# A change to a kernel

A Trainium2 kernel in raw Bass. Each change is traced through the code before it is run; then its result is given, and at the end why.

## The inputs

From the reference program:

~~~python
kernel_name = 'mk_vit_tower_postln_d1_tok_img256_r4_991035'
~~~

The reference program's inputs, by name, type and shape:

~~~text
x: float32 [16, 3, 128, 128]
L0_tok_conv_w: float32 [64, 3, 16, 16]
L0_tok_conv_b: float32 [64]
L0_tok_ln_w: float32 [64]
L0_tok_ln_b: float32 [64]
L0_tok_qkv_w: float32 [192, 64]
L0_tok_qkv_b: float32 [192]
L0_tok_proj_w: float32 [64, 64]
L0_tok_proj_b: float32 [64]
L0_tok_ff_w1: float32 [256, 64]
L0_tok_ff_b1: float32 [256]
L0_tok_ff_w2: float32 [64, 256]
L0_tok_ff_b2: float32 [64]
L0_attn_Wq: float32 [64, 64]
L0_attn_bq: float32 [64]
L0_attn_Wk: float32 [64, 64]
L0_attn_bk: float32 [64]
L0_attn_Wv: float32 [64, 64]
L0_attn_bv: float32 [64]
L0_attn_beta: float32 [2]
L0_ffn_ln1_w: float32 [64]
L0_ffn_ln2_w: float32 [64]
L0_ffn_wq: float32 [64, 64]
L0_ffn_wk: float32 [32, 64]
L0_ffn_wv: float32 [32, 64]
L0_ffn_wo: float32 [64, 64]
L0_ffn_router_w: float32 [8, 64]
L0_ffn_w1: float32 [8, 170, 64]
L0_ffn_w2: float32 [8, 64, 170]
L0_ffn_w3: float32 [8, 170, 64]
~~~

## The kernel

This version passes the check below. Parts that the changes do not touch are left out, as marked.

~~~python
import math
from contextlib import ExitStack
import concourse.bass as bass
from concourse import mybir
ALU = mybir.AluOpType
ACT = mybir.ActivationFunctionType
AX = mybir.AxisListType.X
F32 = mybir.dt.float32
F32R = mybir.dt.float32r
BF16 = mybir.dt.bfloat16
P = 128
B, C, IMG, PATCH = 16, 3, 128, 16
GRID = IMG // PATCH
N = GRID * GRID
D = 64
HALF = 64
COLS = B * N * D // P
HC = COLS // 2
KCH = C * PATCH * PATCH // P
W8 = B // 2
HEADS, HD = 8, 8
SLOTS = HEADS // 2
FF = 256
FH, FHD, FKV = 4, 16, 2
NE, HID = 8, 170
REST = HID - P
PER_REST = P // REST
RESTS = -(-NE // PER_REST)
CH = RESTS + NE
# ... lines 30 to 42 left out
PACK_C = dict(aq=P, ak=P, av=P, centring=P, abq=1, abk=1, abv=D, beta=2, cosines=2 * N,
              fq=P, fq_turned=P, fk=P, fk_turned=P, fv=2 * FKV * FHD, fo=P, router=NE, rope_cos=N, rope_sin=N,
# ... lines 45 to 56 left out
def build(nc, x0, x1, pack_a, pack_b, pack_c, pack_d, pack_e, out):
    with ExitStack() as ctx:
# ... lines 59 to 61 left out
        def sem(name):
            if name not in made:
                made[name] = ctx.enter_context(nc.semaphore(name))
            return made[name]
        idle_bf = sb("idle_bf", [P, 512], BF16)
        PS = ctx.enter_context(nc.psum_tensor("PS", [P, 8, 512], F32))
# ... lines 68 to 78 left out
        def c(name):
            return Cp[:, columns(PACK_C, name)]
# ... lines 81 to 104 left out
        h2 = sb("h2", [P, COLS])
# ... lines 106 to 111 left out
        top = sb("top", [P, 2, HEADS])
# ... lines 113 to 130 left out
        h4f = h0
        rope = shared_f[:, :].rearrange("q (k c) -> q k c", k=4)
        kr = sb("kr", [P, COLS])
        q3 = qf
        vo3 = sb("vo3", [P, 2, W8, FKV, 2, FHD + 1])
# ... lines 136 to 142 left out
        parts = sb("parts", [P, W8, 2, N])
# ... lines 144 to 148 left out
        small = {k: sb("r_" + k, [P, 8, NE]) for k in
                 ("logits", "shift", "silu_minus", "silu_plus", "over_plus", "minus_exp", "rank1", "below1", "others", "more", "rank2",
                  "below2", "below", "chosen", "weights")}
        few = {k: sb("r_" + k, [P, 8]) for k in
               ("top", "sum", "first_rank", "second", "second_rank", "total", "total_eps", "rtotal")}
# ... lines 154 to 174 left out
        def by_block(t, g):
            return half(t, g).rearrange("q (u s d) -> q u s d", u=2, s=2)
        ident_r = sb("ident_r", [P, P], F32R)
        bias_parts = sb("bias_parts", [P, 2, N], F32R)
        def tiles(t):
            return t[:, :].rearrange("q (t d) -> q t d", d=D)
        def half(t, g):
# ... lines 182 to 189 stand in the diff
        DOWN_BANKS = (4, 3, 0, 5, 4, 3, 0, 5)
        REST_SPREAD_BANKS = (0, 5, 2, 6, 1, 3)
        LOGITS_BANK = 4
        ROUTED_BANK = 7
        SPREAD_BANKS = (7, 1, 7, 1, 2, 6, 1, 6)
        FINAL_BANKS = (2, 6)
        REST_BANKS = (4, 7)
        HIGH_AFTER = 3
        PARTS_AT = 6
# ... lines 199 to 205 stand in the diff
        block = ctx.enter_context(nc.Block())
        @block.sync
        def _(sp):
            for n in range(KCH // 2):
# ... lines 210 to 217 left out
            rows = out.rearrange("(s u p) n d -> s (p n) u d", s=2, p=2)
            for g in range(2):
                sp.wait_ge(sem("out_normed"), g + 1)
                sp.dma_start(rows[0][:, 2 * g:2 * g + 2], tiles(out_sb).rearrange("q (u s) d -> q u s d", s=2)[:, 2 * g:2 * g + 2, 0])\
# ... lines 222 to 224 left out
        def _(pe):
            mm, tp = nc.tensor.matmul, nc.tensor.transpose
            ident = a("ident")
            def stay_awake(n, bank, cols=512):
                for _ in range(n):
                    mm(PS[:, bank, 0:cols], idle_bf[:, 0:P], idle_bf[:, 0:cols], start=True, stop=True)
            def conv_products(g, n):
                pe.wait_ge(sem(f"x_loaded{g}_{n}"), 16)
                piece = x1_sb if g else x0_sb
                for k in range(2):
                    for s in range(2):
                        m = mm(PS[HALF * s:HALF * s + HALF, 4 + g, 0:HC], x0_sb[:, n, PAIR + k * D:PAIR + (k + 1) * D],
# ... lines 237 to 240 left out
            def centre_embedding(g):
                pe.wait_ge(sem(f"emb_ready{g}"), 1)
                for u in (2 * g, 2 * g + 1):
                    t = mm(PS[:, CENTRED_BANKS[g], (u % 2) * P:(u % 2 + 1) * P], emb[:, u * P:(u + 1) * P], a("centring"),
# ... lines 245 to 267 left out
            def values(src, w, wide, bank, g):
                for u in (2 * g, 2 * g + 1):
                    at = (u % 2) * 2 * wide
                    t = mm(PS[:, bank, at:at + 2 * wide], src[:, u * P:(u + 1) * P], w, start=True, stop=True)
                return t
            def queries_keys1(g):
                (q_bank, q_at), (k_bank, k_at), _ = QKV_AT[g]
                pe.wait_ge(sem("f1_ready"), g + 1)
                mm(PS[:, q_bank, q_at:q_at + HC], b("wq"), half(f1, g), start=True, stop=True).then_inc(sem("q1_mm"), 1)
                mm(PS[:, k_bank, k_at:k_at + HC], b("wk"), half(f1, g), start=True, stop=True).then_inc(sem("k1_mm"), 1)
            def values1(g):
                values(f1, b("wv"), D, 4 + g, g).then_inc(sem("v1_mm"), 1)
# ... lines 280 to 300 left out
            def mix1(w):
# ... lines 302 to 305 left out
                wide = 2 * (HD + 1)
# ... lines 307 to 340 left out
            mm(PS[:, 2, 0:1], b("proj"), b("bv"), start=True, stop=True).then_inc(sem("proj_bv"), 1)
# ... lines 342 to 362 left out
            pe.wait_ge(sem("att1_probs"), W8 - 1)
# ... lines 364 to 380 left out
            def queries_keys2(g):
                pe.wait_ge(sem("h3_ready"), g + 1)
                mm(PS[:, QUERY2_BANK, 0:HC], c("aq"), half(h3, g), start=True, stop=True).then_inc(sem("q2_mm"), 1)
                mm(PS[:, KEY2_BANK, 0:HC], c("ak"), half(h3, g), start=True, stop=True).then_inc(sem("k2_mm"), 1)
# ... lines 385 to 398 left out
            def values2(g):
                for u in (2 * g, 2 * g + 1):
                    for s in range(2):
                        r = slice(HALF * s, HALF * s + HALF)
                        t = mm(PS[:, PAIR_BANKS[g] + s, (u % 2) * P:(u % 2 + 1) * P].rearrange("q (k d) -> q k d", k=2), h3[r, u * P:(u + 1) * P],
# ... lines 404 to 406 left out
            def mix2(g):
                pe.wait_ge(sem("v2_ready"), g + 1)
                pe.wait_ge(sem("att2_probs"), g + 1)
                for u in (2 * g, 2 * g + 1):
                    for s in range(2):
                        for p in range(2):
                            r = slice(HALF * p, HALF * p + HALF)
                            at = HC + (u % 2) * (D + 1)
                            t = mm(PS[r, PAIR_BANKS[g] + s, at:at + D + 1], p2[r, u, s * HALF:(s + 1) * HALF],
                                   v2[r, 2 * u + s, :], start=True, stop=True)
                t.then_inc(sem("att2_mixed"), 1)
            def open_scores3(i):
                mm(PS[:, 4 * (i // 2) + i % 2, :], ident_bf[:, :], causal_bf[:, :], start=True, stop=True, skip_group_check=True)
# ... lines 420 to 437 left out
            open_scores3(3)
            def turn_h4(g):
                pe.wait_ge(sem("h4n_ready"), g + 1)
# ... lines 441 to 461 stand in the diff
                for w in range(4 * g, 4 * g + 4):
                    for hg in range(2):
                        for s in range(2):
                            rows = slice(HALF * s + 32 * hg, HALF * s + 32 * hg + 32)
                            t = mm(PS[HALF * s:HALF * s + HALF, 4 * g + hg, (w % 4) * P:(w % 4 + 1) * P],
                                   q3[rows, w * N:(w + 1) * N], k3_heads[rows, w].rearrange("q h n -> q (h n)"),
                                   start=False, stop=True, skip_group_check=True)
                t.then_inc(sem("att3_scores"), 2)
            def turn3(i):
                if i >= 2:
                    pe.wait_ge(sem("att3_probs"), i - 1)
                pe.wait_ge(sem("att3_shifted"), i + 1)
                for n in range(4):
                    t = tp(PS[:, 2 + 4 * (i % 2), n * P:(n + 1) * P], shifted[:, i % 2, n * P:(n + 1) * P], ident)
# ... lines 476 to 483 stand in the diff
                    for s in range(2):
                        for p in range(2):
                            of, w = 2 * k + p, 4 * g + 2 * k + p
                            at = ((2 * k + s) * FKV + ch) * wide
                            t = mm(PS[HALF * p:HALF * p + HALF, 3 + 4 * g, at:at + wide],
                                   probs[:, i % 2, of * P + s * HALF:of * P + (s + 1) * HALF],
                                   vo3[:, p, (w // 2) * 2 + s, ch].rearrange("q e d -> q (e d)"), start=True, stop=True)
                t.then_inc(sem("att3_mixed"), 1)
            def open3(g):
                pe.wait_ge(sem("h4_split"), 2 * (g + 1))
                for n in range(2):
                    mm(PS[:, 4 * g, 0:HC], ident_r[:, :], xf[:, g, n], start=(n == 0), stop=(n == 1), skip_group_check=True)
            def output3(g):
                pe.wait_ge(sem("att3_ready"), g + 1)
                for u in (2 * g, 2 * g + 1):
                    t = mm(PS[:, 4 * g, (u % 2) * P:(u % 2 + 1) * P], attended3[:, u * P:(u + 1) * P], c("fo"),
                           start=False, stop=True, skip_group_check=True)
                t.then_inc(sem("fo_mm"), 1)
            def parts_to_features(g):
                pe.wait_ge(sem("parts_ready"), g + 1)
                for s in range(2):
                    for u in (2 * g, 2 * g + 1):
# ... lines 506 to 522 stand in the diff
            mix3(3)
            stay_awake(2, 1)
            parts_to_features(0)
            mixed_to_features("att3", 7, 1)
            def router_products():
                pe.wait_ge(sem("router_made"), 3)
                for t8 in range(8):
                    u, s = t8 // 2, t8 % 2
                    t = mm(PS[:, LOGITS_BANK, t8 * 2 * NE:(t8 + 1) * 2 * NE], xf[:, u // 2, s, (u % 2) * P:(u % 2 + 1) * P],
# ... lines 532 to 543 left out
            for n in range(2 * CH):
                g, ch = n // CH, n % CH
# ... lines 546 to 560 left out
                for v in range(2):
# ... lines 562 to 564 left out
                    mm(up, up_lo[:, at:at + P], moving, start=False, stop=True).then_inc(sem("up_mm"), 1)
            def expert_down(e, bank, tok):
                pe.wait_ge(sem("hh_ready"), CH + RESTS + e + 1)
                ch = RESTS + e
# ... lines 569 to 579 left out
            def spread_routes(e, group):
                rows = slice(4 * NE * group, 4 * NE * (group + 1))
                mm(PS[:, SPREAD_BANKS[e], :], pick[rows, e, :], route_rows[rows, :], start=True, stop=True)\
                    .then_inc(sem("routes_spread"), 1)
            def spread_rests(t, group):
                rows = slice(4 * NE * group, 4 * NE * (group + 1))
# ... lines 586 to 636 left out
        def _(act):
# ... lines 638 to 655 left out
            def squares0(g):
                act.wait_ge(sem("emb_centred"), g + 1)
                f(half(squares, g), PS[:, CENTRED_BANKS[g], 0:HC], ACT.Square).then_inc(sem("ln0_squared"), 1)
            act.wait_ge(sem("pack_a_loaded"), 16)
            act.wait_ge(sem("conv_summed"), 1)
            f(half(emb, 0), PS[:, 4, 0:HC], ACT.Identity, bias=a("conv_b")).then_inc(sem("emb_ready0"), 1)
# ... lines 662 to 668 left out
            f(half(f1, 0), PS[:, FFN1_BANKS[0], 0:HC], ACT.Identity, bias=b("ff2_b")).then_inc(sem("f1_ready"), 1)
# ... lines 670 to 679 left out
            def values1(g):
                act.wait_ge(sem("v1_mm"), g + 1)
                src = PS[HALF:P, 4 + g, 0:HC].rearrange("q (t c e d) -> q t c e d", t=4, c=4, e=2)
# ... lines 683 to 692 left out
            f(half(f1, 1), PS[:, FFN1_BANKS[1], 0:HC], ACT.Identity, bias=b("ff2_b")).then_inc(sem("f1_ready"), 1)
            scale1 = float(HD) ** -0.5
            def attended_copy1(g):
                act.wait_ge(sem("att1_back"), g + 1)
                f(half(attended, g), PS[:, g, 0:HC], ACT.Copy).then_inc(sem("att1_ready"), 1)
            for w in range(W8):
# ... lines 699 to 708 left out
                if w == W8 - 2:
# ... lines 710 to 715 left out
            for g in range(2):
                act.wait_ge(sem("q2_mm"), g + 1)
                f(half(q2, g), PS[:, QUERY2_BANK, 0:HC], ACT.Identity, scale=float(D) ** -0.5, bias=q2_bias[:, :])\
# ... lines 719 to 726 left out
            for g in range(2):
                act.wait_ge(sem("ln1_in"), g + 1)
                f(half(squares, g), half(sum2, g), ACT.Square).then_inc(sem("ln1_squared"), 1)
# ... lines 730 to 733 left out
            for g in range(2):
                act.wait_ge(sem("h4_turned"), g + 1)
                f(half(h4f, g), PS[:, 3 + 4 * g, 0:HC], ACT.Copy, scale=c("ln1")).then_inc(sem("h4f_ready"), 1)
                if g == 0:
                    bring_table(ACT.Exp)
            for g in range(2):
                act.wait_ge(sem("kr_ready"), g + 1)
                for h in range(2):
                    t = f(k3_heads[:, 4 * g:4 * g + 4, h, :], half(kr, g).rearrange("q (w n) -> q w n", n=N),
# ... lines 743 to 755 stand in the diff
                if i >= 2:
                    act.wait_ge(sem("att3_mixed"), i - 1)
                f(probs[:, i % 2, :], PS[:, 2 + 4 * (i % 2), :], ACT.Exp, scale=scale3).then_inc(sem("att3_probs"), 1)
            def attended_copy3(g):
                act.wait_ge(sem("att3_back"), g + 1)
                f(half(attended3, g), PS[:, 3 + 4 * g, 0:HC], ACT.Copy).then_inc(sem("att3_ready"), 1)
# ... lines 762 to 765 left out
            def high_part(g):
                act.wait_ge(sem("rms2_normed"), g + 1)
                f(parts[:, 4 * g:4 * g + 4, 0, :].bitcast(F32R), tiles(h5n)[:, 4 * g:4 * g + 4], ACT.Copy)\
                    .then_inc(sem("high_ready"), 1)
            def turned_copy(g):
# ... lines 771 to 783 stand in the diff
            attended_copy3(1)
            for n in range(2 * CH):
                act.wait_ge(sem("up_mm"), 2 * n + 1)
                if n >= UPBUF:
# ... lines 788 to 795 left out
                if n == ROUTE_AT + 2:
                    act.wait_ge(sem("logits_read"), 1)
                    f(small["silu_plus"][:, :, :], small["shift"][:, :, :], ACT.Silu, scale=-1.0, bias=const(1.0))\
                        .then_inc(sem("router_silu"), 1)
                if n == ROUTE_AT + 3:
                    f(small["silu_minus"][:, :, :], small["shift"][:, :, :], ACT.Silu, bias=const(-1.0))\
                        .then_inc(sem("router_silu"), 1)
                if n == ROUTE_TURN - 1:
                    act.wait_ge(sem("routes_turned"), 1)
                    f(route_rows[:, :], PS[:, ROUTED_BANK, :], ACT.Copy).then_inc(sem("route_rows_made"), 1)
            for t in (4, 5):
                used = REST * len(experts_of(t // 2))
                act.wait_ge(sem("rests_spread"), t - 3)
                f(rest_spread[t - 4][0:used], PS[0:used, REST_SPREAD_BANKS[t], :], ACT.Copy).then_inc(sem("rests_out"), 1)
            for e in range(NE):
# ... lines 811 to 813 left out
                f(spread_w[:, e % 4, :], PS[:, SPREAD_BANKS[e], :], ACT.Copy).then_inc(sem("routes_out"), 1)
            for g in range(2):
# ... lines 816 to 818 left out
                f(half(squares, g), half(h6, g), ACT.Square).then_inc(sem("lnf_squared"), 1)
            roots("lnf", std, 1.0 / D, EPS)
            rows = out.rearrange("(s u p) n d -> s (p n) u d", s=2, p=2)
# ... lines 822 to 826 left out
        def _(pool):
            g_ = nc.gpsimd
            g_.memset(idle_bf[:, :], 0.0).then_inc(sem("set_up"), 1)
# ... lines 830 to 835 left out
            g_.memset(vo[:, :, :, :, :, :], 0.0).then_inc(sem("vo_set"), 1)
            for h2_ in range(2):
                pool.wait_ge(sem("vo_set"), h2_ + 1)
                g_.memset(vo[HALF * h2_:HALF * h2_ + HALF, :, :, :, h2_, HD:HD + 1], 1.0).then_inc(sem("vo_set"), 1)
            pool.wait_ge(sem("vo_set"), 3)
            g_.memset(vo3[:, :, :, :, :, :], 0.0).then_inc(sem("vo_set"), 1)
            for h2_ in range(2):
                pool.wait_ge(sem("vo_set"), h2_ + 4)
                g_.memset(vo3[HALF * h2_:HALF * h2_ + HALF, :, :, :, h2_, FHD:FHD + 1], 1.0).then_inc(sem("vo_set"), 1)
            pool.wait_ge(sem("vo_set"), 6)
            pool.wait_ge(sem("ln0_sq_sum"), 2)
            g_.tensor_scalar(std[:, 4:8], sq_sums[:, 4:8], 1.0 / D, EPS, ALU.mult, ALU.add).then_inc(sem("variance"), 1)
            pool.wait_ge(sem("variance"), 1)
            g_.tensor_tensor(rstd[:, 4:8], std[:, 4:8], minus_half[:, 4:8], ALU.pow).then_inc(sem("ln0_rstd"), 1)
            pool.wait_ge(sem("pack_a_loaded"), 16)
            pool.wait_ge(sem("pack_c_loaded"), 16)
            g_.tensor_scalar(router_s[:, :], c("router"), a("ln2"), None, ALU.mult).then_inc(sem("router_made"), 1)
            pool.wait_ge(sem("router_made"), 1)
            g_.tensor_copy(router_parts[:, 0], router_s[:, :]).then_inc(sem("router_made"), 1)
            pool.wait_ge(sem("router_made"), 2)
            g_.tensor_tensor(router_parts[:, 1], router_s[:, :], router_parts[:, 0].bitcast(F32),
                             ALU.subtract).then_inc(sem("router_made"), 1)
            g_.tensor_copy(causal_bf[:, :].rearrange("q (t n) -> q t n", t=4),
                           c("causal").unsqueeze(1).to_broadcast([P, 4, 2 * N])).then_inc(sem("masks_made"), 1)
            g_.tensor_copy(ident_bf[:, :], a("ident")).then_inc(sem("masks_made"), 1)
            g_.tensor_copy(ident_r[:, :], a("ident"))
            g_.tensor_scalar(q2_bias[:, :], c("abq"), float(D) ** -0.5, None, ALU.mult).then_inc(sem("q2_bias_made"), 1)
            for k in range(2):
                cosines = c("cosines")[:, k * N:(k + 1) * N]
                t = g_.tensor_scalar(cosines, cosines, c("beta")[:, k:k + 1], None, ALU.mult)
            t.then_inc(sem("bias_step"), 1)
            pool.wait_ge(sem("bias_step"), 1)
            g_.tensor_tensor(bias[:, :], c("cosines")[:, 0:N], c("cosines")[:, N:2 * N], ALU.add).then_inc(sem("bias_step"), 1)
            pool.wait_ge(sem("bias_step"), 2)
            g_.tensor_copy(bias_parts[:, 0], bias[:, :]).then_inc(sem("bias_step"), 1)
            pool.wait_ge(sem("bias_step"), 3)
            g_.tensor_tensor(bias_parts[:, 1], bias[:, :], bias_parts[:, 0].bitcast(F32), ALU.subtract).then_inc(sem("bias_step"), 1)
            g_.tensor_copy(pick_rest[:, :, :].rearrange("k t (n j) -> k (t n) j", n=PER_REST),
                           c("pick_rest").unsqueeze(2).to_broadcast([P, 2 * RESTS * PER_REST, REST]))
            g_.tensor_copy(pick[:, :, :].rearrange("k e (s d) -> k e s d", d=D),
# ... lines 876 to 880 left out
            g_.tensor_tensor(down_sums[:, :, :], blocks[:, :, 0:D // 2], blocks[:, :, D // 2:D], ALU.add).then_inc(sem("down_summed"), 1)
            for n, wide in enumerate((16, 8, 4, 2, 1)):
                pool.wait_ge(sem("down_summed"), n + 1)
                g_.tensor_tensor(down_sums[:, :, 0:wide], down_sums[:, :, 0:wide], down_sums[:, :, wide:2 * wide], ALU.add)\
                    .then_inc(sem("down_summed"), 1)
            pool.wait_ge(sem("down_summed"), 6)
            g_.tensor_scalar(down_sums[:, :, 1:2], down_sums[:, :, 0:1], 1.0 / D, None, ALU.mult).then_inc(sem("down_summed"), 1)
            pool.wait_ge(sem("down_summed"), 7)
            g_.tensor_tensor(blocks, blocks, down_sums[:, :, 1:2].to_broadcast([P, CH, D]), ALU.subtract).then_inc(sem("down_centred"), 1)
            pool.wait_ge(sem("ln1_sq_sum"), 2)
# ... lines 891 to 899 stand in the diff
                pool.wait_ge(sem("h4_split"), 2 * g + 1)
                g_.tensor_tensor(xf[:, g, 1], half(h4, g), xf[:, g, 0].bitcast(F32), ALU.subtract).then_inc(sem("h4_split"), 1)
            for g in range(2):
                at = slice(4 * g, 4 * g + 4)
                pool.wait_ge(sem("rms2_sq_sum"), g + 1)
                g_.tensor_tensor(rstd_rms[:, at], sq_sums[:, at], minus_half[:, at], ALU.pow).then_inc(sem("rms2_rstd"), 1)
            def pair(dst, x0, x1, op):
                return g_.tensor_tensor(small[dst][:, :, :], small[x0][:, :, :], x1, op)
# ... lines 908 to 911 left out
            pair("shift", "logits", spread("top"), ALU.subtract).then_inc(sem("logits_read"), 1)
            pool.wait_ge(routed, 3)
            pair("below1", "rank1", spread("first_rank"), ALU.subtract).then_inc(helped, 1)
            pool.wait_ge(sem("router_silu"), 2)
            pool.wait_ge(routed, 4)
            pair("minus_exp", "silu_minus", small["over_plus"][:, :, :], ALU.mult).then_inc(helped, 1)
            pool.wait_ge(routed, 6)
            pair("more", "others", spread("second"), ALU.subtract).then_inc(helped, 1)
            pool.wait_ge(routed, 9)
            pair("below2", "rank2", spread("second_rank"), ALU.subtract).then_inc(helped, 1)
            pool.wait_ge(helped, 4)
            pair("below", "below1", small["below2"][:, :, :], ALU.mult).then_inc(helped, 1)
            pool.wait_ge(routed, 13)
            pair("weights", "chosen", spread("rtotal"), ALU.mult).then_inc(helped, 1)
# ... lines 926 to 928 left out
            g_.tensor_copy(route_parts[:, :, :, 0, :].bitcast(F32R), four).then_inc(helped, 1)
            pool.wait_ge(helped, 7)
            g_.tensor_tensor(route_parts[:, :, :, 1, :], four, route_parts[:, :, :, 0, :], ALU.subtract).then_inc(sem("route_split"), 1)
            for t in (4, 5):
                used = REST * len(experts_of(t // 2))
                pool.wait_ge(sem("rests_out"), t - 3)
                g_.tensor_tensor(hh[0:used, t // 2, t % 2, :], hh[0:used, t // 2, t % 2, :], rest_spread[t - 4][0:used], ALU.mult)\
                    .then_inc(sem("rests_weighted"), 1)
            def sum_pair(dst, other):
                g_.tensor_tensor(product[:, dst], product[:, dst], product[:, other], ALU.add).then_inc(sem("pairs_summed"), 1)
# ... lines 939 to 947 left out
        def _(ve):
            v = nc.vector
            def block_sums(name, w, n):
                v.reduce_sum(means[:, 0:n], w.rearrange("q (n d) -> q n d", d=D), AX).then_inc(sem("block_sums"), 1)
# ... lines 952 to 963 left out
            def invert(name, g, dst, src):
                ts = slice(4 * g, 4 * g + 4)
                ve.wait_ge(sem(name + "_std"), g + 1)
                v.reciprocal(dst[:, ts], src[:, ts]).then_inc(sem(name + "_rstd"), 1)
            def scale(name, g, dst, src, by):
                ts = slice(4 * g, 4 * g + 4)
                ve.wait_ge(sem(name + "_rstd"), g + 1)
                return v.tensor_tensor(tiles(dst)[:, ts], tiles(src)[:, ts], by[:, ts].unsqueeze(2).to_broadcast([P, 4, D]),
# ... lines 972 to 977 left out
            def place0(g):
                ve.wait_ge(sem("emb_turned"), g + 1)
                v.scalar_tensor_tensor(out=half(h0, g).rearrange("q (w n) -> q w n", n=N),
                                       in0=PS[:, 4 + g, 0:HC].rearrange("q (w n) -> q w n", n=N), scalar=a("ln_w"),
                                       in1=pos_b[:, :].unsqueeze(1).to_broadcast([P, W8 // 2, N]),
                                       op0=ALU.mult, op1=ALU.add).then_inc(sem("ffn1_in"), 1)
# ... lines 984 to 987 left out
            def keys1(g):
# ... lines 989 to 992 left out
                v.tensor_scalar(half(kf, g), PS[:, bank, at:at + HC], b("bk"), None, ALU.add).then_inc(sem("kf_ready"), 1)
            def first_slots1(g, slots):
                ve.wait_ge(sem("kf_ready"), g + 1)
                for h in slots:
                    t = v.tensor_scalar(k_slots[:, 4 * g:4 * g + 4, h, :], half(kf, g).rearrange("q (w n) -> q w n", n=N),
                                        b("slot_mask")[:, h:h + 1], None, ALU.mult)
                t.then_inc(sem("k1_dve"), len(slots))
            def values1(g):
                ve.wait_ge(sem("v1_mm"), g + 1)
                src = PS[0:HALF, 4 + g, 0:HC].rearrange("q (t c e d) -> q t c e d", t=4, c=4, e=2)
# ... lines 1003 to 1018 stand in the diff
                rec = r1[:, 4 * g:4 * g + 4, 0:heads]
                v.reciprocal(rec, mix[:, :, :, size]).then_inc(sem(name + "_recip"), 1)
                ve.wait_ge(sem(name + "_recip"), g + 1)
# ... lines 1022 to 1025 left out
            v.tensor_scalar(pos_b[:, :], a("pos"), a("ln_b"), None, ALU.add).then_inc(sem("biases_made"), 1)
# ... lines 1027 to 1032 left out
            v.tensor_scalar(half(emb, 1), PS[:, 5, 0:HC], a("conv_b"), None, ALU.add).then_inc(sem("emb_ready1"), 1)
# ... lines 1034 to 1036 left out
            v.tensor_tensor(proj_bias[:, :], PS[:, 2, 0:1], b("bp"), ALU.add).then_inc(sem("biases_made"), 1)
# ... lines 1038 to 1041 left out
            for w in range(W8):
                bank = SCORE_BANKS[w % 2]
                shift("att1", PS[:, bank:bank + 2, 0:HC].rearrange("q b (h n) -> q b h n", n=N), w)
# ... lines 1045 to 1059 left out
            def residual1(g):
                ve.wait_ge(sem("proj_mm"), g + 1)
                v.scalar_tensor_tensor(out=half(h2, g), in0=PS[:, 2 + g, 0:HC], scalar=proj_bias[:, 0:1],
                                       in1=half(h0, g), op0=ALU.add, op1=ALU.add).then_inc(sem("ffn2_in"), 1)
# ... lines 1064 to 1067 left out
            def ffn2_out(g):
                ve.wait_ge(sem("ffn2_down"), g + 1)
                v.scalar_tensor_tensor(out=half(h3, g), in0=PS[:, 6 + g, 0:HC], scalar=b("ff2_b"),
                                       in1=half(h2, g), op0=ALU.add, op1=ALU.add).then_inc(sem("h3_ready"), 1)
            def keys2(g):
                ve.wait_ge(sem("k2_mm"), g + 1)
                v.tensor_scalar(half(k2, g), PS[:, KEY2_BANK, 0:HC], c("abk"), None, ALU.add).then_inc(sem("k2_dve"), 1)
# ... lines 1075 to 1081 left out
            def shift2(g):
                ts = slice(4 * g, 4 * g + 4)
                rows = PS[:, g, 0:HC].rearrange("q (w n) -> q w n", n=N)
                ve.wait_ge(sem("att2_scores"), g + 1)
                v.reduce_max(s2_top[:, ts], rows, AX).then_inc(sem("att2_top"), 1)
                ve.wait_ge(sem("att2_top"), g + 1)
                v.tensor_tensor(tiles(s2_shift)[:, ts], rows, s2_top[:, ts].unsqueeze(2).to_broadcast([P, 4, N]),
                                ALU.subtract).then_inc(sem("att2_shifted"), 1)
            def values2(g):
                ve.wait_ge(sem("v2_mm"), g + 1)
                v.tensor_tensor(v2[:, 4 * g:4 * g + 4, 0:D].rearrange("q (u s) d -> q u s d", s=2), two_products(g, 0),
                                c("abv").unsqueeze(1).unsqueeze(1).to_broadcast([P, 2, 2, D]), ALU.add).then_inc(sem("v2_ready"), 1)
# ... lines 1094 to 1109 left out
            def residual2(g):
                ve.wait_ge(sem("o2_ready"), g + 1)
                v.tensor_tensor(by_block(sum2, g), two_products(g, 1), by_block(o2, g), ALU.add).then_inc(sem("ln1_in"), 1)
# ... lines 1113 to 1121 left out
            sum_squares("ln1", 1)
            normalised1(1)
            cos_sin = Cp[:, columns(PACK_C, "rope_cos").start:columns(PACK_C, "rope_sin").stop].rearrange(
                "q (k n) -> q k n", k=2).unsqueeze(2).to_broadcast([P, 2, 4, N])
# ... lines 1126 to 1141 stand in the diff
                v.tensor_tensor(tiles(h5n)[:, ts], PS[:, 4 * g, 0:HC].rearrange("q (t d) -> q t d", d=D),
                                rstd_rms[:, ts].unsqueeze(2).to_broadcast([P, 4, D]), ALU.mult).then_inc(sem("rms2_normed"), 1)
            def low_part(g):
                ts = slice(4 * g, 4 * g + 4)
# ... lines 1146 to 1151 left out
            def residual(g):
                v.tensor_tensor(half(h45, g), PS[:, 4 * g, 0:HC], half(h4, g), ALU.add).then_inc(sem("h45_ready"), 1)
            def sum_squares3(g):
                ve.wait_ge(sem("rms2_squared"), g + 1)
                v.reduce_sum(sq_sums[:, 4 * g:4 * g + 4], squares_eps[:, 4 * g:4 * g + 4], AX).then_inc(sem("rms2_sq_sum"), 1)
            def high_part(g):
                ts = slice(4 * g, 4 * g + 4)
                ve.wait_ge(sem("rms2_rstd"), g + 1)
                v.tensor_tensor(parts[:, ts, 0, :].bitcast(F32R), PS[:, 4 * g, 0:HC].rearrange("q (t d) -> q t d", d=D),
# ... lines 1161 to 1172 stand in the diff
            low_part(0)
            divide("att3", 7, 1, FH, FHD)
            turned_copy(0)
            residual(0)
# ... lines 1177 to 1183 left out
            def top_of(dst, src):
                return v.reduce_max(few[dst][:, :], small[src][:, :, :], AX)
            def sum_of(dst, src):
                return v.reduce_sum(few[dst][:, :], small[src][:, :, :], AX)
            for n in range(2 * CH):
                g, ch = n // CH, n % CH
                ve.wait_ge(sem("gated"), n + 1)
                ve.wait_ge(sem("up_mm"), 2 * n + 2)
                v.tensor_tensor(hh[:, ch, :, g * HC:(g + 1) * HC], PS[:, UP_BANKS[n % UPBUF][1], :].rearrange("q (s c) -> q s c", s=2),
# ... lines 1193 to 1202 left out
                if n == ROUTE_AT:
                    ve.wait_ge(sem("logits_mm"), 1)
                    v.reduce_sum(small["logits"][:, :, :], logit_parts, AX).then_inc(sem("logits_made"), 1)
                if n == ROUTE_AT + 1:
                    ve.wait_ge(sem("logits_made"), 1)
                    top_of("top", "logits").then_inc(routed, 1)
# ... lines 1209 to 1222 left out
                if n == ROUTE_AT + 6:
                    ve.wait_ge(routed, 5)
                    v.tensor_reduce(few["second"][:, :], small["others"][:, :, :], AX, ALU.min).then_inc(routed, 1)
# ... lines 1226 to 1238 left out
                if n == ROUTE_AT + 9:
                    ve.wait_ge(routed, 11)
                    v.scalar_tensor_tensor(out=few["total_eps"][:, :], in0=few["sum"][:, :], scalar=1e-9, in1=few["total"][:, :],
                                           op0=ALU.mult, op1=ALU.add).then_inc(routed, 1)
                    ve.wait_ge(routed, 12)
                    v.reciprocal(few["rtotal"][:, :], few["total_eps"][:, :]).then_inc(routed, 1)
                if n in (ROUTE_AT + 10, ROUTE_AT + 11):
                    g = n - ROUTE_AT - 10
                    ts = slice(4 * g, 4 * g + 4)
                    v.reduce_sum(means[:, ts], tiles(h45)[:, ts], AX).then_inc(sem("h45_step"), 1)
                if n in (ROUTE_AT + 12, ROUTE_AT + 13):
# ... lines 1250 to 1252 left out
                    v.scalar_tensor_tensor(out=tiles(h45)[:, ts], in0=means[:, ts].unsqueeze(2).to_broadcast([P, 4, D]),
                                           scalar=-1.0 / D, in1=tiles(h45)[:, ts], op0=ALU.mult, op1=ALU.add).then_inc(sem("h45_step"), 1)
# ... lines 1255 to 1267 left out
            v.tensor_tensor(summed[:, :], product[:, 6], product[:, 7], ALU.add).then_inc(sem("experts_summed"), 1)
            ve.wait_ge(sem("experts_summed"), 1)
            ve.wait_ge(sem("pairs_summed"), 3)
            v.tensor_tensor(summed[:, :], summed[:, :], product[:, 0], ALU.add).then_inc(sem("experts_summed"), 1)
            def total_of(g):
                ve.wait_ge(sem("experts_summed"), 2)
                ve.wait_ge(sem("pairs_summed"), 4)
                v.tensor_tensor(half(summed, g), half(summed, g), half(product[:, 4], g), ALU.add).then_inc(sem("experts_summed"), 1)
# ... lines 1276 to 1279 left out
            def residual_of(g):
                ve.wait_ge(sem("total_turned"), g + 1)
                ve.wait_ge(sem("h45_step"), g + 3)
                v.tensor_tensor(half(h6, g), PS[:, FINAL_BANKS[g], 0:HC], half(h45, g), ALU.add).then_inc(sem("h6_ready"), 1)
# ... lines 1284 to 1295 left out
def layouts(np, t):
# ... lines 1297 to 1343 left out
    turned = (np.arange(FHD) + FHD // 2) % FHD
# ... lines 1345 to 1348 left out
    pack_c = pack(PACK_C, dict(
# ... lines 1350 to 1353 left out
        fq=diag(wq.reshape(D, D).T), fq_turned=diag(wq[:, turned].reshape(D, D).T),
        fk=diag(wk.reshape(D, D).T), fk_turned=diag(wk[:, turned].reshape(D, D).T),
        fv=diag(w("L0_ffn_wv").T), fo=diag(w("L0_ffn_wo").T), router=both(w("L0_ffn_router_w").T),
# ... lines 1357 to 1366 left out
    for ch in range(CH):
        for n, ex in enumerate(experts_of(ch)):
            rows, part = (slice(n * REST, (n + 1) * REST), slice(P, HID)) if ch < RESTS else (slice(0, P), slice(0, P))
# ... lines 1370 to 1389 left out
~~~

## The check

Each version is built for the chip and then run in the instruction-level simulator with its race detector on. The run must end, and the outputs must be finite and agree with the reference within bounds. A version can fail by a data race, a semaphore race, a deadlock, NaN or inf, wrong values, a read of memory that it has not written, or a refusal by the build. The simulator fills memory that was never written with NaN and refuses most reads of bytes that still belong to an earlier tile.

## Change 1, to the kernel above

~~~diff
--- before.py
+++ after.py
@@ -182,8 +182,8 @@
             return t[:, g * HC:(g + 1) * HC]
         def vo_part(h2, p, g):
             return vo[HALF * h2:HALF * h2 + HALF, p, 4 * g:4 * g + 4, :, h2, 0:HD]
-        def vo3_part(h2, p, g):
-            return vo3[HALF * h2:HALF * h2 + HALF, p, 4 * g:4 * g + 4, :, h2, 0:FHD]
+        def vo3_part(h2, p):
+            return vo3[HALF * h2:HALF * h2 + HALF, p, :, :, h2, 0:FHD]
         SCORE_BANKS = (6, 2)
         TURNED_BANKS = ((1, 4), (3, 7))
         UP_BANKS = ((2, 6), (1, 3), (0, 5))
@@ -199,7 +199,8 @@
         ROUTE_AT = 7
         ROUTE_TURN = 2 * CH - 1
         CENTRED_BANKS = (6, 7)
-        TURNED_PAIR_BANKS = (2, 6)
+        TURNED_PAIR_BANKS = ((2, 6), (2, 7))
+        VALUES3_BANK = 3
         TURNED2_BANKS = (0, 1)
         QKV_AT = (((0, 0), (1, 0), (4, 0)), ((1, 0), (5, HC), (5, 0)))
         FFN1_BANKS = (6, 1)
@@ -441,21 +442,24 @@
                 for u in (2 * g, 2 * g + 1):
                     t = tp(PS[:, 3 + 4 * g, (u % 2) * P:(u % 2 + 1) * P], h4n[:, u * P:(u + 1) * P], ident)
                 t.then_inc(sem("h4_turned"), 1)
-            def values3(g):
-                values(h4f, c("fv"), FKV * FHD, 3 + 4 * g, g).then_inc(sem("v3_mm"), 1)
+            def values3():
+                wide = 2 * FKV * FHD
+                for u in range(4):
+                    t = mm(PS[:, VALUES3_BANK, u * wide:(u + 1) * wide], h4f[:, u * P:(u + 1) * P], c("fv"), start=True, stop=True)
+                t.then_inc(sem("v3_mm"), 1)
+            def turned_part(g, name):
+                n = int(name.endswith("turned"))
+                return mm(PS[:, TURNED_PAIR_BANKS[g][name[:2] == "fq"], n * HC:(n + 1) * HC], c(name), half(h4f, g), start=True, stop=True)
             def turned_pair(g, pair):
                 pe.wait_ge(sem("h4f_ready"), g + 1)
-                for n, name in enumerate(pair):
-                    t = mm(PS[:, TURNED_PAIR_BANKS[pair[0] == "fq"], n * HC:(n + 1) * HC], c(name), half(h4f, g), start=True, stop=True)
-                t.then_inc(sem("qk3_mm"), 1)
+                turned_part(g, pair[0])
+                turned_part(g, pair[1]).then_inc(sem("qk3_mm"), 1)
             turn_h4(0)
             turned_pair(0, ("fk", "fk_turned"))
             turn_h4(1)
             turned_pair(0, ("fq", "fq_turned"))
             pe.wait_ge(sem("rope_k"), 1)
             turned_pair(1, ("fk", "fk_turned"))
-            pe.wait_ge(sem("rope_q"), 1)
-            turned_pair(1, ("fq", "fq_turned"))
             def scores3(g):
                 pe.wait_ge(sem("q3_ready"), g + 1)
                 pe.wait_ge(sem("k3_ready"), g + 1)
@@ -476,8 +480,8 @@
                 t.then_inc(sem("att3_turned"), 1)
             def mix3(i):
                 g, ch = i // 2, i % 2
-                if ch == 0:
-                    pe.wait_ge(sem("v3_ready"), g + 1)
+                if i == 0:
+                    pe.wait_ge(sem("v3_ready"), 1)
                 pe.wait_ge(sem("att3_probs"), i + 1)
                 wide = 2 * (FHD + 1)
                 for k in range(2):
@@ -506,17 +510,18 @@
                         t = tp(PS[:, TURNED_BANKS[s][g], (u % 2) * P:(u % 2 + 1) * P], parts[:, 2 * u + s].rearrange("q l d -> q (l d)"), ident)
                 t.then_inc(sem("parts_turned"), 1)
             scores3(0)
-            values3(0)
-            values3(1)
-            scores3(1)
+            values3()
+            turned_part(1, "fq")
             turn3(0)
+            turned_part(1, "fq_turned").then_inc(sem("qk3_mm"), 1)
             turn3(1)
             mix3(0)
             mix3(1)
-            turn3(2)
+            scores3(1)
             mixed_to_features("att3", 3, 0)
             open3(0)
             output3(0)
+            turn3(2)
             turn3(3)
             mix3(2)
             open3(1)
@@ -743,13 +748,12 @@
                           ACT.Copy, scale=c("fhead_mask")[:, h:h + 1])
                 t.then_inc(sem("k3_ready"), 1)
             scale3 = float(FHD) ** -0.5
-            def values3(g):
-                act.wait_ge(sem("v3_mm"), g + 1)
+            def values3():
+                act.wait_ge(sem("v3_mm"), 1)
                 for h2_ in range(2):
                     for p in range(2):
-                        src = PS[HALF * p:HALF * (p + 1), 3 + 4 * g, 0:P].rearrange(
-                            "q (t c d) -> q t c d", t=4, c=FKV)
-                        t = f(vo3_part(h2_, p, g), src, ACT.Copy)
+                        src = PS[HALF * p:HALF * (p + 1), VALUES3_BANK, 0:2 * P].rearrange("q (t c d) -> q t c d", t=W8, c=FKV)
+                        t = f(vo3_part(h2_, p), src, ACT.Copy)
                 t.then_inc(sem("v3_ready"), 1)
             def probabilities3(i):
                 act.wait_ge(sem("att3_turned"), i + 1)
@@ -771,13 +775,12 @@
                 act.wait_ge(sem("parts_turned"), g + 1)
                 f(xf[:, g, 1, :], PS[:, TURNED_BANKS[1][g], 0:HC], ACT.Copy).then_inc(sem("xf_ready1"), 1)
             act.wait_ge(sem("vo_set"), 6)
-            values3(0)
+            values3()
             probabilities3(0)
             probabilities3(1)
-            values3(1)
-            probabilities3(2)
             attended_copy3(0)
             squares3(0)
+            probabilities3(2)
             probabilities3(3)
             bring_table(ACT.Silu)
             turned_copy(0)
@@ -891,9 +894,8 @@
             g_.tensor_scalar(std[:, :], sq_sums[:, :], 1.0 / D, EPS, ALU.mult, ALU.add).then_inc(sem("variance"), 1)
             pool.wait_ge(sem("variance"), 2)
             g_.tensor_tensor(rstd[:, :], std[:, :], minus_half[:, :], ALU.pow).then_inc(sem("ln1_rstd"), 2)
-            for g in range(2):
-                pool.wait_ge(sem("rope_q"), g + 1)
-                g_.tensor_tensor(half(q3, g), half(rope[:, 2], g), half(rope[:, 3], g), ALU.add).then_inc(sem("q3_ready"), 1)
+            pool.wait_ge(sem("rope_q"), 2)
+            g_.tensor_tensor(half(q3, 1), half(rope[:, 2], 1), half(rope[:, 3], 1), ALU.add).then_inc(sem("q3_ready"), 1)
             for g in range(2):
                 pool.wait_ge(sem("h4_ready"), g + 1)
                 g_.tensor_copy(xf[:, g, 0], half(h4, g)).then_inc(sem("h4_split"), 1)
@@ -1003,16 +1005,22 @@
                 for h2_ in range(2):
                     t = v.tensor_copy(vo_part(h2_, 0, g), src[:, :, :, h2_, :])
                 t.then_inc(sem("v1_dve"), 1)
-            def shift(name, rows, n):
+            def tops_of(n):
+                return top[:, n % 2, :].rearrange("q (b h) -> q b h", b=2)
+            def highest(name, rows, n):
                 ve.wait_ge(sem(name + "_scores"), n + 1)
+                v.reduce_max(tops_of(n), rows, AX).then_inc(sem(name + "_top"), 1)
+            def less_highest(name, rows, n):
                 if n >= 2:
                     ve.wait_ge(sem(name + "_turned"), n - 1)
-                tops = top[:, n % 2, :].rearrange("q (b h) -> q b h", b=2)
-                v.reduce_max(tops, rows, AX).then_inc(sem(name + "_top"), 1)
+                tops = tops_of(n)
                 ve.wait_ge(sem(name + "_top"), n + 1)
                 v.tensor_tensor(shifted[:, n % 2, :].rearrange("q (b h n) -> q b h n", b=2, n=N), rows,
                                 tops.unsqueeze(3).to_broadcast([P, 2, 4, N]), ALU.subtract)\
                     .then_inc(sem(name + "_shifted"), 1)
+            def shift(name, rows, n):
+                highest(name, rows, n)
+                less_highest(name, rows, n)
             def divide(name, bank, g, heads, size):
                 ve.wait_ge(sem(name + "_mixed"), (4 if name == "att1" else 2) * (g + 1))
                 mix = PS[:, bank, 0:4 * heads * (size + 1)].rearrange("q (w h d) -> q w h d", w=4, h=heads)
@@ -1126,16 +1134,22 @@
             def rotate(g, pair):
                 ve.wait_ge(sem("qk3_mm"), 2 * g + pair + 1)
                 return v.tensor_tensor(rope[:, 2 * pair:2 * pair + 2, g * HC:(g + 1) * HC].rearrange("q k (w n) -> q k w n", n=N),
-                                       PS[:, TURNED_PAIR_BANKS[pair], :].rearrange("q (k w n) -> q k w n", k=2, n=N),
+                                       PS[:, TURNED_PAIR_BANKS[g][pair], :].rearrange("q (k w n) -> q k w n", k=2, n=N),
                                        cos_sin, ALU.mult)
-            for g in range(2):
+            def rotated_keys(g):
                 rotate(g, 0).then_inc(sem("rope_k"), 1)
                 ve.wait_ge(sem("rope_k"), g + 1)
                 v.tensor_tensor(half(kr, g), half(rope[:, 0], g), half(rope[:, 1], g), ALU.add).then_inc(sem("kr_ready"), 1)
-                rotate(g, 1).then_inc(sem("rope_q"), 1)
+            rotated_keys(0)
+            rotate(0, 1).then_inc(sem("rope_q"), 1)
+            ve.wait_ge(sem("rope_q"), 1)
+            v.tensor_tensor(half(q3, 0), half(rope[:, 2], 0), half(rope[:, 3], 0), ALU.add).then_inc(sem("q3_ready"), 1)
+            rotated_keys(1)
+            def rows3(i):
+                g, hg = i // 2, i % 2
+                return PS[:, 4 * g + hg, :].rearrange("q (b h n) -> q b h n", b=2, n=N)
             def shift3(i):
-                g, hg = i // 2, i % 2
-                shift("att3", PS[:, 4 * g + hg, :].rearrange("q (b h n) -> q b h n", b=2, n=N), i)
+                shift("att3", rows3(i), i)
             def normalised(g):
                 ts = slice(4 * g, 4 * g + 4)
                 ve.wait_ge(sem("rms2_rstd"), g + 1)
@@ -1161,12 +1175,14 @@
                                 rstd_rms[:, ts].unsqueeze(2).to_broadcast([P, 4, D]), ALU.mult).then_inc(sem("high_ready"), 1)
             shift3(0)
             shift3(1)
-            shift3(2)
+            rotate(1, 1).then_inc(sem("rope_q"), 1)
             scale("ln1", 0, h4, sum2, rstd).then_inc(sem("h4_ready"), 1)
             scale("ln1", 1, h4, sum2, rstd).then_inc(sem("h4_ready"), 1)
             divide("att3", 3, 0, FH, FHD)
-            shift3(3)
+            shift3(2)
+            highest("att3", rows3(3), 3)
             sum_squares3(0)
+            less_highest("att3", rows3(3), 3)
             high_part(0)
             normalised(0)
             ve.wait_ge(sem("rms2_normed"), 1)
~~~

### Trace

**Step 1. Hunks in order.**
- `vo3_part(h2, p)` now covers all eight windows.
- `TURNED_PAIR_BANKS = ((2, 6), (2, 7))` and `VALUES3_BANK = 3` are new.
- PE: `values3()` is four matmuls, 64 columns each, in bank 3. `turned_part` is split out. The `rope_q` wait and the early g=1 query pair are removed.
- `mix3` waits `v3_ready` 1 once.
- PE order: scores3(0), values3, fq(1), turn3(0), fq_turned(1), turn3(1), mix3(0), mix3(1), scores3(1), features, open3(0), output3(0), turn3(2), turn3(3), mix3(2), open3(1), mix3(3).
- ACT: one `values3()`; `probabilities3(2)` moves after `squares3(0)`.
- Pool: only q3 half 1, after `rope_q` 2.
- DVE: `shift` is split into `highest` and `less_highest`. DVE makes q3 half 0, `rotate(1, 1)` comes after shift3(1), and shift3(2) comes after divide.

**Step 2. Shapes of values3.** `wide = 2*2*16 = 64`, so u=0 writes 0:64, u=2 writes 128:192 and u=3 writes 192:256. `c("fv")` has 64 columns, which matches. ACT reads `0:2*P` as 8×2×16 = 256 elements with t = 2u+s. The destination `vo3[64 rows, p, :, :, h2, 0:16]` is 8×2×16. `mix3` reads `vo3[:, p, (w // 2) * 2 + s, ch]`, the same 2u+s index. The values land as before.

**Step 3. Bank 3.** Its former content is turn_h4(0), read by ACT before `h4f_ready` 1. PE has waited `h4f_ready` 2 in `turned_pair(1, fk)`, which also makes both h4f halves ready. mix3(0) then overwrites columns 0 onward: does ACT still read values there? `if i == 0: pe.wait_ge(sem("v3_ready"), 1)` follows the last of the four ACT copies, and ACT is a strict FIFO. Those copies also fill windows 4..7, so mix3(2) needs no second wait. Its own bank is 7.

**Step 4. Bank 7.** turn_h4(1) is read by ACT before `h4f_ready` 2, already awaited when fq(1) writes 0:256. fq_turned(1) writes 256:512 and increments `qk3_mm` to 4. `rotate(1, 1)` waits 2+1+1 = 4, so it does not read while PE is still writing. mix3(2) overwrites bank 7: scores3(1) before it waits `q3_ready` 2, whose second increment comes from Pool after `rope_q` 2, the completion of that read. Ordered.

**Step 5. Banks 2 and 6.** Bank 2 holds fk(0), read by rotate(0,0); PE waits `rope_k` 1 before fk(1). turn3(0) then overwrites fk(1) without the `k3_ready` 2 wait that used to precede it. Is rotate(1,0) complete? DVE itself runs `ve.wait_ge(sem("rope_k"), g + 1)` with value 2 in `rotated_keys(1)`, before shift3(0), and turn3(0) waits `att3_shifted` 1. Bank 6 holds fq(0). DVE waits `rope_q` 1 before q3 half 0, and turn3(1) waits `att3_shifted` 2. Both reads precede the overwrites.

**Step 6. q3_ready has two incrementers.** Could Pool's increment meet PE's wait for 1? Pool waits `rope_q` 2, which needs `qk3_mm` 4, which PE issues only after scores3(0) has passed `q3_ready` 1. Thus the first wait is met by DVE alone and the second needs both. The DVE add reads rope written one instruction earlier, with `ve.wait_ge(sem("rope_q"), 1)` between. `rope_q` and `rope_k` are incremented by DVE only.

**Step 7. Start of the chain, for deadlock.** DVE rotate(0,0) needs `qk3_mm` 1, rotate(0,1) needs 2, rotate(1,0) needs 3. PE issues all three needing only h4n, h4f and `rope_k` 1. ACT makes k3 for g=0 and g=1 (`kr_ready` 2 follows `qk3_mm` 3), then needs `v3_mm` 1, which comes after scores3(0). shift3(0) and shift3(1) need `att3_scores` 1 and 2, and scores3(0) adds 2. rotate(1,1) needs `qk3_mm` 4, behind turn3(0), which needs `att3_shifted` 1: already given. Pool is released, then scores3(1). No cycle here.

**Step 8. Middle and end of the chain.** The two h4 scales need `ln1_rstd`, which Pool makes before its `rope_q` wait. divide needs `att3_mixed` 2; mix3(0) and mix3(1) need `att3_probs` 1 and 2, which ACT gives before attended_copy3(0). shift3(2) needs `att3_scores` 3; scores3(1) makes 4. `highest` 3 needs 4. sum_squares3(0) needs ACT's squares3(0), behind output3(0), which PE issues before turn3(2). It needs `h4_split` 2 from Pool and `att3_ready` 1, both reachable. less_highest(3) needs `att3_turned` 2, already reached. turn3(2) waits `att3_probs` 1 and `att3_shifted` 3; turn3(3) waits 2 and 4. ACT probabilities3(2) waits `att3_turned` 3 and `att3_mixed` 1. All are satisfiable.

**Step 9. top and shifted.** `highest` no longer waits on turned before it overwrites `top[:, n % 2]`. For att3 n=2 and n=3, divide has waited `att3_mixed` 2, which implies turned 2 and thus shifted 2: the old tops are consumed. For att1, scores of n≥2 overwrite the bank pair that shift n−2 reads; the PE wait for that is in omitted lines, though the reuse of `SCORE_BANKS` requires it. `shifted` is still guarded by the turned wait in `less_highest`.

**Step 10. Banks 0, 1, 4, 5.** scores3(1) accumulates in 4 and 5 on masks that `open_scores3` opened; none of the moved instructions writes them between. open3(0) overwrites bank 0 after PE has waited `att3_shifted` 2. open3(1) overwrites bank 4 after turn3(2) waited shifted 3. The Trainium skill requires engines to be kept apart per bank and quadrant, and these waits do so.

**Step 11. SBUF reuse.** rope is a view of `shared_f`, and rotate(1,1) with Pool's read now happens while probabilities3(0) and (1) may write `probs`. The declarations of `shared_f` and `probs` are left out, so an alias cannot be checked. `shifted` was already unordered with Pool's rope read before, and `xf` stays behind it in Pool's order. The late h4f reads end before `qk3_mm` 4, ahead of the h4 scales. `q3 = qf` was last used in attention 2, long complete.

**Step 12. Legality.** Pool still touches only SBUF. DVE's q3 add has two full-partition SBUF inputs in the same starting quadrant. Matmul outputs stay within one bank, and `name[:2] == "fq"` and `endswith("turned")` select the intended slots.

**Step 13. Weighing.** No fault appears in the printed lines. The riskiest access is turn3(0) writing bank 2 over the fk(1) products, closed by DVE's own `rope_k` 2 wait before shift3(0). Next is mix3(2) over bank 7, closed by `q3_ready` 2. The remaining doubt is an unseen alias of `shared_f`. The forecast is a pass.

Verdict before the run: it passes the check (chance of passing: 87 in 100).

### Result

The version passed the check.

## Why change 1 passed

A near version failed with a data race:

~~~text
PsumBankConflict: PSUM bank conflict (core 0): PE WRITE(PS) and the earlier DVE READ(PS) both use PSUM bank 6, partitions 0-31, and nothing orders them: the earlier instruction is DVE instruction #84 and engine PE is only synchronized with DVE instructions through #83.
Prior Instruction I-1306 : DVE TensorTensor wait:S[qk3_mm]>=4 out=[dt.float32@shared_f_set+1280:[[2048, 128], [512, 2], [1, 256]]] in=[dt.float32@PS_set+3072:[[4096, 128], [1, 512]], dt.float32@pack_c_sb_set+1420:[[1721, 128], [64, 2], [0, 4], [1, 64]]] op=AluOpType.mult  update:S[rope_q]++1
[cut]
~~~

From that version to this one (the hunks that bear on the fault; 4 others are left out):

~~~diff
--- before.py
+++ after.py
@@ -200,5 +200,6 @@
         ROUTE_TURN = 2 * CH - 1
         CENTRED_BANKS = (6, 7)
-        TURNED_PAIR_BANKS = (2, 6)
+        TURNED_PAIR_BANKS = ((2, 6), (2, 7))
+        VALUES3_BANK = 3
         TURNED2_BANKS = (0, 1)
         QKV_AT = (((0, 0), (1, 0), (4, 0)), ((1, 0), (5, HC), (5, 0)))
@@ -442,11 +443,16 @@
                     t = tp(PS[:, 3 + 4 * g, (u % 2) * P:(u % 2 + 1) * P], h4n[:, u * P:(u + 1) * P], ident)
                 t.then_inc(sem("h4_turned"), 1)
-            def values3(g):
-                values(h4f, c("fv"), FKV * FHD, 3 + 4 * g, g).then_inc(sem("v3_mm"), 1)
+            def values3():
+                wide = 2 * FKV * FHD
+                for u in range(4):
+                    t = mm(PS[:, VALUES3_BANK, u * wide:(u + 1) * wide], h4f[:, u * P:(u + 1) * P], c("fv"), start=True, stop=True)
+                t.then_inc(sem("v3_mm"), 1)
+            def turned_part(g, name):
+                n = int(name.endswith("turned"))
+                return mm(PS[:, TURNED_PAIR_BANKS[g][name[:2] == "fq"], n * HC:(n + 1) * HC], c(name), half(h4f, g), start=True, stop=True)
             def turned_pair(g, pair):
                 pe.wait_ge(sem("h4f_ready"), g + 1)
-                for n, name in enumerate(pair):
-                    t = mm(PS[:, TURNED_PAIR_BANKS[pair[0] == "fq"], n * HC:(n + 1) * HC], c(name), half(h4f, g), start=True, stop=True)
-                t.then_inc(sem("qk3_mm"), 1)
+                turned_part(g, pair[0])
+                turned_part(g, pair[1]).then_inc(sem("qk3_mm"), 1)
             turn_h4(0)
             turned_pair(0, ("fk", "fk_turned"))
@@ -505,8 +511,8 @@
                 t.then_inc(sem("parts_turned"), 1)
             scores3(0)
-            turned_pair(1, ("fq", "fq_turned"))
-            values3(0)
+            values3()
+            turned_part(1, "fq")
             turn3(0)
-            values3(1)
+            turned_part(1, "fq_turned").then_inc(sem("qk3_mm"), 1)
             turn3(1)
             mix3(0)
@@ -1131,5 +1135,5 @@
                 ve.wait_ge(sem("qk3_mm"), 2 * g + pair + 1)
                 return v.tensor_tensor(rope[:, 2 * pair:2 * pair + 2, g * HC:(g + 1) * HC].rearrange("q k (w n) -> q k w n", n=N),
-                                       PS[:, TURNED_PAIR_BANKS[pair], :].rearrange("q (k w n) -> q k w n", k=2, n=N),
+                                       PS[:, TURNED_PAIR_BANKS[g][pair], :].rearrange("q (k w n) -> q k w n", k=2, n=N),
                                        cos_sin, ALU.mult)
             def rotated_keys(g):
~~~

The tightest spot is the read in `rotate(1, 1)`. It now runs after `shift3(1)`, and PE no longer waits on `rope_q` or `q3_ready` 2 before `turn3(1)`, whose output bank is `2 + 4 * (i % 2)` = 6.

The near version used `TURNED_PAIR_BANKS = (2, 6)` for both halves. Its message names the read exactly. `qk3_mm>=4` is the wait of `rotate(1, 1)`, input offset 3072 = 6 × 512 is bank 6, and output offset 1280 = 2 × 512 + 256 is rope slot 2, half 1. The PE writer is not named. It is likely `turn3(1)`: its `att3_shifted` 2 wait covers DVE through `shift3(1)`, likely #83, but not #84.

Here `((2, 6), (2, 7))` puts the second half's queries in bank 7, and `rotate` reads `TURNED_PAIR_BANKS[g][pair]`. Bank 7 is free because `values3()` puts all values in `VALUES3_BANK = 3`. Its next writer, `mix3(2)`, comes after `scores3(1)`. That waits for `q3_ready` 2, whose second increment Pool gives only after `rope_q` 2. Bank 6 then holds only the first half's queries, whose read is complete at DVE's `rope_q` 1 wait, before `shift3(0)`.

The rule, one bank and quadrant for one engine at a time, is in the message and in the Trainium skill's PSUM page.

On a chip. No chip run of this version is shown, and a pass in the simulator leaves that open.

The trace in hindsight. The forecast was right. Steps 4 and 5 decided it: bank 7 is closed by `q3_ready` 2 through `rope_q` 2, and bank 6 by `rope_q` 1 before the shifts. Step 13 ranked bank 2 as the riskiest; the near run shows that the choice of bank for `rotate(1, 1)` was the tight place, which step 4 had covered. Step 9 rested on a left-out PE wait for attention 1, and step 11 left a possible alias of `shared_f` and `probs` open. The pass shows no fault from either in the simulator. Step 8 took the wait of `squares3` from left-out lines.

To carry over. When a PSUM read is moved later in its engine's queue and a wait on it is dropped from the writing engine, find the next writer of that bank and check that its semaphore count covers the moved read, not only the instruction before it.
